# A change to a kernel

A Trainium2 kernel in Tile for eight cores. Each change is traced through the code before it is run; then its result is given, and at the end why.

## The inputs

From the reference program:

~~~python
kernel_name = 'mk_hybrid_d1_jaxref_r8_749510'
~~~

The reference program's inputs, by name, type and shape, before any split over the cores:

~~~text
L0_attn_a_h: bfloat16 [8, 512, 128]
L0_attn_a_Wl: bfloat16 [128, 128]
L0_attn_a_Wr: bfloat16 [128, 128]
L0_attn_a_att_l: bfloat16 [1, 16]
L0_attn_a_att_r: bfloat16 [1, 16]
L0_attn_a_Wf: bfloat16 [128, 128]
L0_attn_a_ln_gamma: bfloat16 [128]
L0_attn_a_ln_beta: bfloat16 [128]
L0_attn_b_Wq: bfloat16 [128, 128]
L0_attn_b_Wk: bfloat16 [128, 128]
L0_attn_b_Wv: bfloat16 [128, 128]
L0_attn_b_Wo: bfloat16 [128, 128]
L0_attn_b_bo: bfloat16 [128]
L0_ffn_router_w: bfloat16 [8, 128]
L0_ffn_w1: bfloat16 [8, 128, 512]
L0_ffn_w2: bfloat16 [8, 512, 128]
~~~

## The kernel

This version passes the check below.

~~~python
import numpy as np
import concourse.bass as bass
from concourse import mybir
F32 = mybir.dt.float32
BF16 = mybir.dt.bfloat16
U32 = mybir.dt.uint32
I32 = mybir.dt.int32
ACT = mybir.ActivationFunctionType
ALU = mybir.AluOpType
AX = mybir.AxisListType
P = 128
EPS = 1e-5
SHIFT, LO, TINY, BIG = 50.0, 1e-30, 1e-37, 1e30
BOUND = ((SHIFT + 81.0) / (128.0 * 8.0 ** -0.5)) ** 8
def input_shard_spec():
    return {"L0_attn_a_h": (("core_a", "core_b", "hbm"), None, None)}
def _consts():
    import ml_dtypes
    bf = ml_dtypes.bfloat16
    p = np.arange(P)
    ident = np.eye(P)
    upper = (p[:, None] < p[None, :]).astype(np.float32)
    incl = upper + ident
    ones = np.ones((P, P))
    block = (p[:, None] // 16 == p[None, :] // 16).astype(np.float32)
    rep16 = (p[:, None] == p[None, :] % 16).astype(np.float32)
    diag = (p[:, None] <= p[None, :]).astype(np.float32)
    off = (p[:, None] > p[None, :]).astype(np.float32)
    sel = (((p[:, None] // 8) % 4) == np.arange(4)[None, :]).astype(np.float32)
    thr = np.broadcast_to(1024.0 * np.arange(9)[None, :], (P, 9))
    iota = np.broadcast_to(np.arange(8.0)[None, :], (P, 8))
    a1 = np.concatenate([ident, block, ones, rep16], 1).astype(bf)
    head = (p[:, None] // 8 == p[None, :] // 8).astype(np.float32)
    a2 = np.concatenate([head, upper, incl, diag, off, -30000.0 * (1 - diag), -30000.0 * (1 - off)], 1).astype(bf)
    f = np.concatenate([sel, thr, iota, np.full((P, 1), EPS), np.ones((P, 1)), ident], 1).astype(np.float32)
    dim = 8
    inv = 1.0 / 10000.0 ** (np.arange(0, dim, 2, dtype=np.float32) / dim)
    fr = np.arange(512, dtype=np.float32)[:, None] * inv[None, :].astype(np.float32)
    emb = np.concatenate([fr, fr], -1)
    cos, sin = np.cos(emb).T, np.sin(emb).T
    sgn = np.where(np.arange(8) < 4, -1.0, 1.0)[:, None]
    cosT = np.tile(cos, (16, 1))
    sinT = np.tile(sin * sgn, (16, 1))
    sc = 8.0 ** -0.5
    cs = np.concatenate([cosT * sc, sinT * sc, cosT, sinT], 1).astype(bf)
    r, e = np.arange(64) // 8, np.arange(64) % 8
    base = np.stack([(e[:, None] < np.arange(8)) | ((e[:, None] == np.arange(8)) & (r[:, None] < k)) for k in range(8)])
    return a1, a2, f, cs, base.astype(np.float32)
def kernel(tc, ins, outs):
    nc = tc.nc
    out = outs[0]
    x_d = ins["L0_attn_a_h"]
    consts = _consts()
    a1_d, a2_d, f_d, cs_d, base_d = (nc.inline_tensor(v, name=f"c_{i}") for i, v in enumerate(consts))
    with (
        tc.sbuf_pool(name="cst", bufs=1) as cst,
        tc.sbuf_pool(name="wk", bufs=2) as wk,
        tc.sbuf_pool(name="hp", bufs=10) as hp,
        tc.psum_pool(name="pb", bufs=2) as pb,
        tc.psum_pool(name="py", bufs=2) as py,
        tc.psum_pool(name="ps", bufs=2) as ps,
    ):
        uid = [0]
        def nm(s):
            uid[0] += 1
            return f"{s}_{uid[0]}"
        def C(shape, dt, name):
            return cst.tile(shape, dt, name=nm(name))
        def B(shape, dt, name):
            return pb.tile(shape, dt, name=nm(name), tag="b")
        def Y(shape, dt, name):
            return py.tile(shape, dt, name=nm(name), tag="y")
        def S(shape, dt, name):
            return ps.tile(shape, dt, name=nm(name), tag="s")
        def load(eng, shape, src, name, dt=BF16):
            t = C(shape, dt, name)
            eng.dma_start(out=t[:], in_=src)
            return t
        nc.scalar.preload_act_table_set("natural_log_exp_and_others")
        x_sb = C([P, 4, P], BF16, "x_sb")
        nc.sync.dma_start(out=x_sb[:].rearrange("p (a b) d -> p a b d", b=2), in_=x_d[0].rearrange("(a p b) d -> p a b d", a=2, b=2))
        wr_raw = load(nc.scalar, [P, P], ins["L0_attn_a_Wr"][:, :], "wr_raw")
        ca = load(nc.sync, [P, 4 * P], a1_d[:, :], "ca")
        ident, block, ones, rep16 = (ca[:, i * P:(i + 1) * P] for i in range(4))
        att16 = load(nc.scalar, [16, 1], ins["L0_attn_a_att_r"][:, :].rearrange("o d -> d o"), "att16")
        wf_raw = load(nc.sync, [P, P], ins["L0_attn_a_Wf"][:, :], "wf_raw")
        cf = load(nc.sync, [P, consts[2].shape[1]], f_d[:, :], "cf", F32)
        sel4, thr, iota, one1 = cf[:, 0:4], cf[:, 4:13], cf[:, 13:21], cf[:, 22:23]
        identf = cf[:, 23:23 + P]
        epsc = C([P, 1], F32, "epsc")
        nc.vector.memset(epsc[:], EPS)
        rw_raw = load(nc.sync, [8, P], ins["L0_ffn_router_w"][:, :], "rw_raw")
        gam = load(nc.sync, [P, P], ins["L0_attn_a_ln_gamma"][:].unsqueeze(0).to_broadcast([P, P]), "gam")
        bet = load(nc.sync, [P, P], ins["L0_attn_a_ln_beta"][:].unsqueeze(0).to_broadcast([P, P]), "bet")
        wq_raw, wk_raw, wv_raw, wo_raw = (load(nc.sync, [P, P], ins["L0_attn_b_" + k][:, :], k) for k in ("Wq", "Wk", "Wv", "Wo"))
        ca2 = load(nc.sync, [P, 7 * P], a2_d[:, :], "ca2")
        w1 = C([P, 8, 512], BF16, "w1")
        w2 = C([P, 8, 4, P], BF16, "w2")
        for n, c in enumerate((0, 4)):
            nc.sync.dma_start(out=w1[:, c:c + 4], in_=ins["L0_ffn_w1"][c:c + 4].rearrange("e d f -> d e f"))
            nc.sync.dma_start(out=w2[:, c:c + 4], in_=ins["L0_ffn_w2"][c:c + 4].rearrange("e (p j) d -> p e j d", j=4))
        head, upper, incl = (ca2[:, i * P:(i + 1) * P] for i in range(3))
        masks, bars = ca2[:, 3 * P:5 * P], ca2[:, 5 * P:7 * P]
        cs = load(nc.sync, [P, 4, 512], cs_d[:, :].rearrange("p (a t) -> p a t", a=4), "cs")
        bo = load(nc.gpsimd, [P, P], ins["L0_attn_b_bo"][:].unsqueeze(0).to_broadcast([P, P]), "bo")
        pid = nc.gpsimd.partition_id()
        before = load(nc.gpsimd, [64, 8], base_d[bass.ds(pid, 1), :, :].rearrange("o p e -> (o p) e"), "before", F32)
        def H(t, a):
            return t[:, 2 * a:2 * a + 2]
        def stats(src, a0, n, mv, by_act=False):
            st = wk.tile([P, 4, 6], F32, name=nm("st"), tag="st")
            for t in range(n):
                nc.vector.bn_stats(st[:, t, :], src[:, a0 + t, :])
            for t in range(n):
                nc.vector.bn_aggr(mv[:, a0 + t, :], st[:, t, :])
            v = mv[:, a0:a0 + n, 1]
            if by_act:
                ln = wk.tile([P, n], F32, name=nm("ln"), tag="ln")
                nc.scalar.activation(ln[:], v, ACT.Ln, bias=epsc[:])
                return nc.scalar.activation(v, ln[:], ACT.Exp, scale=-0.5)
            w = wk.tile([P, n], F32, name=nm("nw_w"), tag="nw_w")
            a = wk.tile([P, n], F32, name=nm("nw_a"), tag="nw_a")
            r = wk.tile([P, n], F32, name=nm("nw_r"), tag="nw_r")
            nc.vector.tensor_scalar(w[:], v, EPS, -0.5, op0=ALU.add, op1=ALU.mult)
            nc.vector.tensor_scalar(r[:].bitcast(I32), w[:].bitcast(I32), -0.5, float(0x5F3759DF - 2**22 - 2**30), op0=ALU.mult, op1=ALU.add)
            for it in range(2):
                for t in range(n):
                    c = slice(t, t + 1)
                    nc.vector.scalar_tensor_tensor(a[:, c], r[:, c], r[:, c], w[:, c], op0=ALU.mult, op1=ALU.mult)
                for t in range(n):
                    c = slice(t, t + 1)
                    nc.vector.scalar_tensor_tensor(v[:, c] if it else r[:, c], a[:, c], 1.5, r[:, c], op0=ALU.add, op1=ALU.mult)
        def normalize(dst, src, mv, a0, n):
            for t in range(a0, a0 + n):
                last = nc.vector.tensor_scalar(dst[:, t, :], src[:, t, :], mv[:, t, 0:1], mv[:, t, 1:2], op0=ALU.subtract, op1=ALU.mult)
            return last
        def transposed(src, name):
            pt = S([P, P], BF16, "pt")
            nc.tensor.transpose(pt[:], src[:], ident)
            w = C([P, P], BF16, name)
            nc.scalar.copy(w[:], pt[:])
            return w
        mv0 = C([P, 4, 2], F32, "mv0")
        stats(x_sb, 0, 4, mv0, by_act=True)
        hn = C([P, 4, P], BF16, "hn")
        normalize(hn, x_sb, mv0, 0, 4)
        WrT = transposed(wr_raw, "WrT")
        attp = S([P, 1], F32, "attp")
        nc.tensor.matmul(attp[:], rep16[0:16, :], att16[:], start=True, stop=True)
        attf = C([P, 1], F32, "attf")
        nc.scalar.copy(attf[:], attp[:])
        Afull = C([P, P], BF16, "Afull")
        nc.scalar.activation(Afull[:], block, ACT.Copy, scale=attf[:, 0:1])
        gp = S([P, P], F32, "gp")
        nc.tensor.matmul(gp[:], wr_raw[:], Afull[:], start=True, stop=True)
        G01 = C([P, P], BF16, "G01")
        nc.scalar.activation(G01[:], gp[:], ACT.Copy, scale=0.01)
        WfT = transposed(wf_raw, "WfT")
        pt = Y([P, 512], BF16, "ptT")
        for t in range(4):
            nc.tensor.transpose(pt[:, t * P:(t + 1) * P], hn[:, t, :], ident)
        hnT = C([P, 512], BF16, "hnT")
        nc.vector.tensor_copy(hnT[:], pt[:])
        frT = Y([P, 512], F32, "frT")
        nc.tensor.matmul(frT[:], WrT[:], hnT[:], start=True, stop=True)
        lk = C([P, 512], BF16, "lk")
        nc.scalar.activation(lk[:], frT[:], ACT.Relu, scale=0.99)
        srT = S([P, 512], F32, "srT")
        nc.tensor.matmul(srT[:], G01[:], hnT[:], start=True, stop=False)
        scored = nc.tensor.matmul(srT[:], Afull[:], lk[:], start=False, stop=True)
        nmax = C([P, 1], F32, "nmax")
        nc.vector.tensor_reduce(nmax[:], srT[:], axis=AX.X, op=ALU.max, negate=True)
        pa = C([P, 512], F32, "pa")
        la = C([P, 1], F32, "la")
        nc.scalar.activation(pa[:], srT[:], ACT.Exp, bias=nmax[:], accum_out=la[:])
        scr = C([P, 512], F32, "scr")
        ctx = C([P, 1], F32, "ctx")
        nc.vector.scalar_tensor_tensor(scr[:], pa[:], 1.0, frT[:], op0=ALU.mult, op1=ALU.mult, accum_out=ctx[:])
        rl = C([P, 1], F32, "rl")
        nc.vector.reciprocal(rl[:], la[:])
        c32 = C([P, 1], F32, "c32")
        chi, clo = C([P, 1], BF16, "chi"), C([P, 1], BF16, "clo")
        nc.vector.tensor_scalar(c32[:], ctx[:], rl[:, 0:1], None, op0=ALU.mult)
        nc.vector.tensor_scalar(chi[:], ctx[:], rl[:, 0:1], None, op0=ALU.mult)
        nc.vector.tensor_tensor(clo[:], c32[:], chi[:], op=ALU.subtract)
        okp = C([P, 1], F32, "okp")
        def rotated(w):
            r = C([P, P], BF16, "rot")
            wv, rv = (t[:].rearrange("p (h u i) -> p h u i", u=2, i=4) for t in (w, r))
            nc.gpsimd.tensor_copy(rv[:, :, 0, :], wv[:, :, 1, :])
            nc.gpsimd.tensor_copy(rv[:, :, 1, :], wv[:, :, 0, :])
            return r
        ws = {}
        g, G = C([P, 2, P], F32, "g"), C([P, 2, P], BF16, "G")
        f = C([P, 2], F32, "f")
        def b_weights():
            for k, raw in (("q", wq_raw), ("ku", wk_raw), ("v", wv_raw), ("o", wo_raw)):
                ws[k] = transposed(raw, "w" + k)
            ws["qr"] = rotated(ws["q"])
            gp = S([P, 2, P], F32, "gp")
            for n, k in enumerate(("q", "ku")):
                nc.tensor.matmul(gp[:, n, :], ws[k][:], ws[k][:], start=True, stop=True)
            nc.scalar.copy(g[:], gp[:])
            nc.gpsimd.tensor_scalar(G[:], g[:], 1e4, -1e4, op0=ALU.min, op1=ALU.max)
            nc.gpsimd.tensor_tensor(G[:], G[:], head.unsqueeze(1).to_broadcast([P, 2, P]), op=ALU.mult)
        def b_norms():
            g2p = S([P, 2, P], F32, "g2p")
            for n in range(2):
                nc.tensor.matmul(g2p[:, n, :], G[:, n, :], G[:, n, :], start=True, stop=True)
            for n in range(2):
                nc.scalar.activation(g[:, n, :], g2p[:, n, :], ACT.Square, accum_out=f[:, n:n + 1])
        def b_bound():
            fb = C([P, 2], BF16, "fb")
            nc.gpsimd.tensor_copy(fb[:], f[:])
            fh_ = S([P, 2], F32, "fhead")
            nc.tensor.matmul(fh_[:], head, fb[:], start=True, stop=True)
            nc.scalar.copy(f[:], fh_[:])
            nc.gpsimd.tensor_scalar(okp[:], f[:, 0:1], f[:, 1:2], BOUND, op0=ALU.mult, op1=ALU.is_le)
        def b_key_weights():
            wk_ok = C([P, P], BF16, "wk_ok")
            nc.gpsimd.tensor_scalar(wk_ok[:], wk_raw[:], okp[:, 0:1], None, op0=ALU.mult)
            ws["k"] = transposed(wk_ok, "wk")
            ws["kr"] = rotated(ws["k"])
        with tc.issue_after(scored.ins):
            b_weights()
        fh = Y([P, P], F32, "fh")
        nc.tensor.matmul(fh[:], chi[:].to_broadcast([P, P]), WfT[:], start=True, stop=False)
        nc.tensor.matmul(fh[:], clo[:].to_broadcast([P, P]), WfT[:], start=False, stop=True)
        xb = C([P, 4, P], F32, "xb")
        nc.gpsimd.tensor_tensor(xb[:], x_sb[:], bet[:].unsqueeze(1).to_broadcast([P, 4, P]), op=ALU.add)
        y = C([P, 4, P], F32, "y")
        z = C([P, 4, P], F32, "z")
        x1 = C([P, 4, P], F32, "x1")
        mv1 = C([P, 4, 2], F32, "mv1")
        def attn_a_y(a):
            for t in (2 * a, 2 * a + 1):
                nc.vector.scalar_tensor_tensor(y[:, t, :], x_sb[:, t, :], mv0[:, t, 1:2], fh[:], op0=ALU.mult, op1=ALU.add)
        def attn_a_tail(a, by_act):
            stats(y, 2 * a, 2, mv1, by_act)
            for t in (2 * a, 2 * a + 1):
                nc.vector.scalar_tensor_tensor(z[:, t, :], y[:, t, :], mv1[:, t, 0:1], gam[:], op0=ALU.subtract, op1=ALU.mult)
            for t in (2 * a, 2 * a + 1):
                nc.vector.scalar_tensor_tensor(x1[:, t, :], z[:, t, :], mv1[:, t, 1:2], xb[:, t, :], op0=ALU.mult, op1=ALU.add)
        rsum = C([8, 1], F32, "rsum")
        rwc = C([8, P], F32, "rwc")
        rwT = C([P, 8], F32, "rwT")
        def router_weights():
            nc.vector.tensor_reduce(rsum[:], rw_raw[:], axis=AX.X, op=ALU.add)
            nc.vector.tensor_scalar(rsum[:], rsum[:], 1.0 / P, None, op0=ALU.mult)
            nc.vector.tensor_scalar(rwc[:], rw_raw[:], rsum[:, 0:1], None, op0=ALU.subtract)
            ptr = S([P, 8], F32, "ptr")
            nc.tensor.transpose(ptr[:], rwc[:], identf[0:8, 0:8])
            nc.vector.tensor_copy(rwT[:], ptr[:])
        def warm(n, after):
            w = B([P, 4, 256], F32, "warm")
            with tc.issue_after(after.ins):
                for i in range(n):
                    nc.tensor.matmul(w[:, i % 4, :], ident, ca[:, 0:256], start=True, stop=True)
        class Moe:
            def __init__(self, x_in, dst):
                self.x_in, self.dst = x_in, dst
                self.mv = C([P, 4, 2], F32, "mv")
                self.xn = C([P, 4, P], BF16, "xn")
                self.xTf = C([P, 4, P], F32, "xTf")
                self.xnT = C([P, 4, P], BF16, "xnT")
                self.top = C([P, 4, 8], F32, "top")
                self.idx = C([P, 4, 8], U32, "idx")
                self.mk = C([P, 4, 2, 8], BF16, "mk")
                self.M = C([P, 4, 8], BF16, "M")
                self.ybf = C([P, 2, 8, 2, P], BF16, "ybf")
                self.D = C([P, 4, 8, P], BF16, "D")
                self.cw = C([P, 4, 8], F32, "cw")
                self.cwb = C([P, 4, 8], BF16, "cwb")
                self.sum = C([P, 4, P], F32, "sum")
            def prep(self, a, by_act=False, fill=False):
                pf = S([P, 2, P], F32, "pf")
                for b in range(2):
                    t_ = nc.tensor.transpose(pf[:, b, :], self.x_in[:, 2 * a + b, :], identf)
                self.rstd = stats(self.x_in, 2 * a, 2, self.mv, by_act)
                if fill:
                    warm(8, t_)
                normalize(self.xn, self.x_in, self.mv, 2 * a, 2)
                pt = S([P, 2, P], BF16, "ptx")
                for b in range(2):
                    t_ = nc.tensor.transpose(pt[:, b, :], self.xn[:, 2 * a + b, :], ident)
                if fill:
                    warm(2, t_)
                nc.vector.tensor_copy(H(self.xnT, a), pt[:])
                nc.vector.tensor_copy(H(self.xTf, a), pf[:])
            def route(self, a):
                lg = S([P, 2, 8], F32, "lg")
                for b in range(2):
                    nc.tensor.matmul(lg[:, b, :], self.xTf[:, 2 * a + b, :], rwT[:], start=True, stop=True)
                for b in range(2):
                    nc.vector.max(self.top[:, 2 * a + b, :], lg[:, b, :])
                for b in range(2):
                    nc.vector.max_index(self.idx[:, 2 * a + b, :], self.top[:, 2 * a + b, :], lg[:, b, :])
                mk = H(self.mk, a)
                nc.vector.tensor_tensor(mk, H(self.idx, a)[:, :, 0:2].unsqueeze(3).to_broadcast([P, 2, 2, 8]),
                                        iota.unsqueeze(1).unsqueeze(1).to_broadcast([P, 2, 2, 8]), op=ALU.is_equal)
                nc.vector.tensor_tensor(H(self.M, a), mk[:, :, 0, :], mk[:, :, 1, :], op=ALU.add)
            def counts(self, ok=None):
                n = P + (2 if ok is not None else 0)
                M = self.M
                cp = S([8, n], F32, "cp")
                for t in range(4):
                    nc.tensor.matmul(cp[:, 0:P], M[:, t, :], ones, start=t == 0, stop=t == 3, skip_group_check=True)
                if ok is not None:
                    nc.tensor.matmul(cp[:, P:n], ones[:, 0:8], ok, start=True, stop=True, skip_group_check=True)
                cnt = C([8, n], F32, "cnt")
                nc.vector.tensor_copy(cnt[:], cp[:])
                allc = C([64, n], F32, "allc")
                with tc.collective(replica_groups=[list(range(8))], shared_outs=[allc[:]], sems=1) as cc:
                    (recv,) = cc.sems
                    inc = cc.remote_dma_broadcast_einops(allc[:], cnt[:], remote_sem=recv, repeat="R p f -> S (R p) f")
                    cc.wait_inc(recv, inc, acquire=[allc[:]])
                rk = S([P, 2, 2, 8], F32, "rk")
                Mv = M[:].rearrange("p (a b) e -> p a b e", b=2)
                def mm(o, l, r, **kw):
                    nc.tensor.matmul(o, l, r, skip_group_check=True, **kw)
                mm(rk[:], upper, Mv[:, :, 1:2, :].to_broadcast([P, 2, 2, 8]), start=True, stop=False)
                mm(rk[:, :, 0, :], upper, Mv[:, :, 0, :], start=False, stop=False)
                mm(rk[:, :, 1, :], incl, Mv[:, :, 0, :], start=False, stop=False)
                for b in range(2):
                    mm(rk[:, 1, :, :], ones, Mv[:, 0, b:b + 1, :].to_broadcast([P, 2, 8]), start=False, stop=False)
                top, wt = self.top, C([P, 4, 2], F32, "wt")
                nc.vector.tensor_tensor(wt[:, :, 0], top[:, :, 0], top[:, :, 1], op=ALU.subtract)
                nc.vector.tensor_tensor(wt[:, :, 0], wt[:, :, 0], self.mv[:, :, 1], op=ALU.mult)
                nc.scalar.activation(wt[:, :, 0], wt[:, :, 0], ACT.Tanh, scale=0.5)
                nc.vector.tensor_scalar(wt[:, :, 1], wt[:, :, 0], -0.5, 0.5, op0=ALU.mult, op1=ALU.add)
                nc.vector.tensor_scalar(wt[:, :, 0], wt[:, :, 0], 0.5, 0.5, op0=ALU.mult, op1=ALU.add)
                mm(rk[:], allc[:, 0:P], before[:].unsqueeze(1).unsqueeze(1).to_broadcast([64, 2, 2, 8]), start=False, stop=True)
                rk4 = rk[:].rearrange("p a b e -> p (a b) e")
                mkr = C([P, 4, 2, 8], F32, "mkr")
                nc.vector.tensor_tensor(mkr[:], self.mk[:], rk4.unsqueeze(2).to_broadcast([P, 4, 2, 8]), op=ALU.mult)
                pos = C([P, 8], F32, "pos")
                nc.vector.tensor_reduce(pos[:], mkr[:].rearrange("p t k e -> p (t k) e"), axis=AX.X, op=ALU.add)
                ge = C([P, 8, 9], F32, "ge")
                nc.vector.tensor_tensor(ge[:], pos[:].unsqueeze(2).to_broadcast([P, 8, 9]), thr.unsqueeze(1).to_broadcast([P, 8, 9]), op=ALU.is_ge)
                oh = C([P, 8, 8], F32, "oh")
                nc.vector.tensor_tensor(oh[:], ge[:, :, 0:8], ge[:, :, 1:9], op=ALU.subtract)
                nc.vector.tensor_tensor(oh[:], oh[:], wt[:].rearrange("p t k -> p (t k)").unsqueeze(2).to_broadcast([P, 8, 8]), op=ALU.mult)
                ohv = oh[:].rearrange("p (t k) c -> p t k c", k=2)
                nc.vector.tensor_tensor(self.cw[:], ohv[:, :, 0, :], ohv[:, :, 1, :], op=ALU.add)
                nc.vector.tensor_copy(self.cwb[:], self.cw[:])
                return allc
            def up(self, a, c):
                hps = B([P, 4, 256], F32, "hps")
                for j in range(4):
                    nc.tensor.matmul(hps[:, j, :], w1[:, c, j::4], H(self.xnT, a).rearrange("p b q -> p (b q)"), start=True, stop=True)
                ht = hp.tile([P, 4, 2, P], BF16, name=nm("ht"), tag="ht")
                self.last = nc.scalar.activation(ht[:].rearrange("p j b q -> p (j b q)"), hps[:].rearrange("p j q -> p (j q)"), ACT.Gelu)
                return ht
            def down(self, a, c, ht, keep, pool):
                if c >= keep:
                    yp = Y([P, 2, P], F32, "yd")
                else:
                    if c % 2 == 0:
                        self.yp = Y([P, 2, 2, P], F32, "yp")
                    yp = self.yp[:, c % 2]
                for b in range(2):
                    for j in range(4):
                        nc.tensor.matmul(yp[:, b, :], ht[:, j, b, :], w2[:, c, j, :], start=j == 0, stop=j == 3)
                d, s = H(self.dst, a), H(self.sum, a)
                if c >= keep:
                    for b in range(2):
                        nc.vector.scalar_tensor_tensor(d[:, b, :] if c == 7 else s[:, b, :], yp[:, b, :], self.cw[:, 2 * a + b, c:c + 1],
                                                       s[:, b, :], op0=ALU.mult, op1=ALU.add)
                elif c % 2:
                    nc.scalar.copy(self.ybf[:, a, c - 1:c + 1], self.yp[:])
                if c == keep - 1:
                    self.gather(a, keep, d if keep == 8 else s, pool)
            def gather(self, a, n, d, pool):
                D = H(self.D, a)
                for b, lo, hi, eng in pool:
                    eng.tensor_tensor(D[:, b, lo:hi], ident.unsqueeze(1).to_broadcast([P, hi - lo, P]),
                                      self.cwb[:, 2 * a + b, lo:hi].unsqueeze(2).to_broadcast([P, hi - lo, P]), op=ALU.mult)
                acc = S([P, 2, P], F32, "acc")
                for b in range(2):
                    for c in range(n):
                        nc.tensor.matmul(acc[:, b, :], D[:, b, c, :], self.ybf[:, a, c, b, :], start=c == 0, stop=c == n - 1)
                nc.vector.tensor_tensor(d, acc[:], H(self.x_in, a), op=ALU.add)
            def work(self, a, keep, pool):
                return [(lambda c=c: self.up(a, c), lambda ht, c=c: self.down(a, c, ht, keep, pool)) for c in range(8)]
        x2 = C([P, 4, P], F32, "x2")
        xq = C([P, 4, P], BF16, "xq")
        xqT = C([P, 512], BF16, "xqT")
        qk = C([P, 2, 512], BF16, "qk")
        k4 = C([P, 4, 512], BF16, "k4")
        va = C([P, 4, 16, 9], BF16, "va")
        nc.gpsimd.memset(va[:], 1.0)
        shift = C([P, 1], F32, "shift")
        nc.gpsimd.memset(shift[:], -SHIFT)
        tiny = C([1, P], BF16, "tiny")
        nc.gpsimd.memset(tiny[:], TINY)
        sums = C([1, 32, 9], BF16, "sums")
        nc.gpsimd.memset(sums[:], 0.0)
        nc.gpsimd.memset(sums[:, :, 8], 1.0)
        x2b = C([P, 4, P], F32, "x2b")
        mv2 = C([P, 4, 2], F32, "mv2")
        okb = C([P, 2], F32, "okb")
        okh = C([P, 2], BF16, "okh")
        ready = [None]
        def b_qk(a, wk_, wkr_):
            sl = slice(256 * a, 256 * a + 256)
            pa_ = S([P, 2, 256], F32, "qk_a")
            nc.tensor.matmul(pa_[:, 0, :], ws["q"][:], xqT[:, sl], start=True, stop=True)
            nc.tensor.matmul(pa_[:, 1, :], wk_[:], xqT[:, sl], start=True, stop=True)
            t1 = wk.tile([P, 2, 256], BF16, name=nm("t1"), tag="t1")
            nc.vector.tensor_tensor(t1[:], pa_[:], cs[:, 0:4:2, sl], op=ALU.mult)
            pr_ = S([P, 2, 256], F32, "qk_r")
            nc.tensor.matmul(pr_[:, 0, :], ws["qr"][:], xqT[:, sl], start=True, stop=True)
            nc.tensor.matmul(pr_[:, 1, :], wkr_[:], xqT[:, sl], start=True, stop=True)
            t2 = wk.tile([P, 2, 256], BF16, name=nm("t2"), tag="t2")
            nc.vector.tensor_tensor(t2[:], pr_[:], cs[:, 1:4:2, sl], op=ALU.mult)
            nc.vector.tensor_tensor(qk[:, :, sl], t1[:], t2[:], op=ALU.add)
            for i in range(4):
                ready[0] = nc.vector.tensor_scalar(k4[:, i, sl], qk[:, 1, sl], sel4[:, i:i + 1], None, op0=ALU.mult)
        def b_prep(a, by_act=False):
            stats(x2, 2 * a, 2, mv2, by_act)
            normalize(xq, x2, mv2, 2 * a, 2)
            nc.gpsimd.tensor_tensor(H(x2b, a), H(x2, a), bo[:].unsqueeze(1).to_broadcast([P, 2, P]), op=ALU.add)
            pt = S([P, 2, P], BF16, "ptq")
            for b in range(2):
                nc.tensor.transpose(pt[:, b, :], xq[:, 2 * a + b, :], ident)
            sl = slice(256 * a, 256 * a + 256)
            nc.vector.tensor_copy(xqT[:, sl].rearrange("p (q b) -> p b q", b=2), pt[:])
            b_qk(a, ws["k"], ws["kr"])
            vp = S([P, 2, P], F32, "vp")
            for n in range(2):
                nc.tensor.matmul(vp[:, n, :], xqT[:, (2 * a + n) * P:(2 * a + n + 1) * P], ws["v"][:], start=True, stop=True)
            nc.vector.tensor_copy(va[:, 2 * a:2 * a + 2, :, 0:8], vp[:].rearrange("p n (h d) -> p n h d", d=8))
        def new_op():
            op = Y([P, 2, 16, 9], F32, "op")
            nc.tensor.matmul(op[:].rearrange("p n h d -> p (n h d)"), tiny[:], sums[:].rearrange("o h d -> o (h d)"), start=True, stop=False, skip_group_check=True)
            return op
        def b_attend(a, on_pe):
            op = new_op()
            blocks = [(0, 0, 256), (1, 128, 128)] if a == 0 else [(1, 256, 128), (2, 256, 256), (3, 384, 128)]
            units = []
            for j, q0, nq in blocks:
                per = 512 // nq
                banks = [(j, q0, nq, g, range(i, i + per)) for i in range(0, 4, per) for g in range(4)]
                units += [banks[n:n + 2] for n in range(0, len(banks), 2)]
            last = [None]
            def scores(u):
                sp = B([P, 2, 512], F32, "sp")
                j, q0, nq = u[0][:3]
                m0 = q0 - j * P
                barred = units.index(u) in on_pe
                if barred:
                    for b in range(2):
                        nc.tensor.matmul(sp[:, b, :], ident, bars[:, m0:m0 + nq].unsqueeze(1).to_broadcast([P, 512 // nq, nq]),
                                         start=True, stop=False, skip_group_check=True)
                for n in range(len(u[0][4])):
                    for b, (j, q0, nq, g, hs) in enumerate(u):
                        gs = slice(32 * g, 32 * g + 32)
                        nc.tensor.matmul(sp[:, b, n * nq:(n + 1) * nq], k4[gs, hs[n], j * P:(j + 1) * P], qk[gs, 0, q0:q0 + nq],
                                         start=not barred, stop=True, tile_position=(32 * g, 0), skip_group_check=barred)
                pr = hp.tile([P, 2, 512], BF16, name=nm("pr"), tag="ht")
                last[0] = nc.scalar.activation(pr[:].rearrange("p a q -> p (a q)"), sp[:].rearrange("p a q -> p (a q)"), ACT.Exp, bias=shift[:])
                if barred:
                    return pr
                prv = pr[:].rearrange("p a (n q) -> p (a n) q", q=nq)
                with tc.issue_after(ready[0].ins):
                    nc.vector.tensor_tensor(prv, prv, masks[:, m0:m0 + nq].unsqueeze(1).to_broadcast([P, 1024 // nq, nq]), op=ALU.mult)
                return pr
            def values(u, pr):
                for b, (j, q0, nq, g, hs) in enumerate(u):
                    for n, i in enumerate(hs):
                        for q in range(0, nq, P):
                            qb = (q0 + q) // P - 2 * a
                            h = 4 * g + i
                            nc.tensor.matmul(op[:, qb, h, :], pr[:, b, n * nq + q:n * nq + q + P], va[:, j, h, :],
                                             start=False, stop=True, skip_group_check=True)
            stream([(lambda u=u: scores(u), lambda pr, u=u: values(u, pr)) for u in units])
            return op, last[0]
        def b_attend_safe(a):
            op = new_op()
            neg = C([P, 2, P], F32, "neg")
            nc.vector.tensor_scalar(neg[:, 0, :], upper, BIG, -BIG, op0=ALU.mult, op1=ALU.add)
            nc.vector.tensor_scalar(neg[:, 1, :], upper, -BIG, None, op0=ALU.mult)
            for qb in (2 * a, 2 * a + 1):
                k0 = 1 if qb == 0 else 0
                blocks = range(k0, 2)
                for g in range(4):
                    gs = slice(32 * g, 32 * g + 32)
                    sp = B([P, 4, 2, P], F32, "sps")
                    for i in range(4):
                        nc.tensor.matmul(sp[:, i, k0:2, :], qk[gs, 0, qb * P:(qb + 1) * P], k4[gs, i, (qb - 1 + k0) * P:(qb + 1) * P],
                                         start=True, stop=True, tile_position=(32 * g, 0))
                    sm = wk.tile([P, 4, 2, P], F32, name=nm("sm"), tag="sm")
                    nc.vector.tensor_tensor(sm[:, :, k0:2, :], sp[:, :, k0:2, :], neg[:, k0:2, :].unsqueeze(1).to_broadcast([P, 4, 2 - k0, P]), op=ALU.add)
                    mx = wk.tile([P, 4], F32, name=nm("mx"), tag="mx")
                    nc.vector.tensor_reduce(mx[:], sm[:, :, k0:2, :], axis=AX.XY, op=ALU.max, negate=True)
                    pr = hp.tile([P, 4, 2, P], BF16, name=nm("prs"), tag="ht")
                    pt = S([P, 4, 2, P], BF16, "pts")
                    for i in range(4):
                        nc.scalar.activation(pr[:, i, k0:2, :], sm[:, i, k0:2, :], ACT.Exp, bias=mx[:, i:i + 1])
                        for kb in blocks:
                            nc.tensor.transpose(pt[:, i, kb, :], pr[:, i, kb, :], ident)
                    pk = hp.tile([P, 4, 2, P], BF16, name=nm("pks"), tag="ht")
                    nc.vector.tensor_copy(pk[:, :, k0:2, :], pt[:, :, k0:2, :])
                    for i in range(4):
                        for kb in blocks:
                            h = 4 * g + i
                            nc.tensor.matmul(op[:, qb - 2 * a, h, :], pk[:, i, kb, :], va[:, qb - 1 + kb, h, :],
                                             start=False, stop=True, skip_group_check=True)
            return op
        def b_out(a, op, x3, watch):
            rl2 = wk.tile([P, 2, 16], F32, name=nm("rl2"), tag="rl2")
            nc.vector.reciprocal(rl2[:], op[:, :, :, 8])
            ob = wk.tile([P, 2, P], BF16, name=nm("ob"), tag="ob")
            nc.vector.tensor_tensor(ob[:].rearrange("p n (h d) -> p n h d", d=8), op[:, :, :, 0:8], rl2[:].unsqueeze(3).to_broadcast([P, 2, 16, 8]), op=ALU.mult)
            if watch:
                t = wk.tile([P, 2, 16], F32, name=nm("okt"), tag="okt")
                nc.vector.scalar_tensor_tensor(t[:], op[:, :, :, 8], LO, ones[:, 0:32].rearrange("p (n h) -> p n h", n=2), op0=ALU.is_ge, op1=ALU.mult,
                                               accum_out=okb[:, a:a + 1])
                nc.vector.tensor_tensor(okh[:, a:a + 1], okb[:, a:a + 1], okp[:], op=ALU.mult)
            pt = S([P, 2, P], BF16, "pto")
            for n in range(2):
                nc.tensor.transpose(pt[:, n, :], ob[:, n, :], ident)
            obT = wk.tile([P, 256], BF16, name=nm("obT"), tag="obT")
            nc.vector.tensor_copy(obT[:], pt[:].rearrange("p n q -> p (n q)"))
            pp = S([P, 2, P], F32, "pp")
            for b in range(2):
                nc.tensor.matmul(pp[:, b, :], obT[:, b::2], ws["o"][:], start=True, stop=True)
            nc.vector.tensor_tensor(H(x3, a), pp[:], H(x2b, a), op=ALU.add)
        def stream(work, lag=2):
            held = []
            for first, second in work:
                held.append((second, first()))
                if len(held) > lag:
                    f, r = held.pop(0)
                    f(r)
            for f, r in held:
                f(r)
        def store(x4, a):
            every = C([P, 8, 256], BF16, "every")
            with tc.collective(replica_groups=[list(range(8))], shared_outs=[every[:]], sems=1) as cc:
                (recv,) = cc.sems
                inc = cc.remote_dma_broadcast_einops(every[:], H(x4, a).rearrange("p t d -> p (t d)"), remote_sem=recv, repeat="R p f -> S p R f")
                cc.wait_inc(recv, inc, acquire=[every[:]])
            ov = out[:, :, :].rearrange("r (a p b) d -> a p r (b d)", a=2, b=2)[a]
            nc.sync.dma_start(out=ov[:, 0:4], in_=every[:, 0:4, :])
            nc.scalar.dma_start(out=ov[:, 4:8], in_=every[:, 4:8, :])
        m1 = Moe(x1, x2)
        router_weights()
        attn_a_y(0)
        attn_a_tail(0, True)
        m1.prep(0, True, True)
        with tc.issue_after(m1.rstd.ins):
            nc.scalar.preload_act_table_set("gelu_and_others")
            b_norms()
            attn_a_y(1)
            attn_a_tail(1, False)
            m1.prep(1)
            m1.route(0)
            m1.route(1)
            m1.counts()
            b_bound()
            b_key_weights()
            first = ((0, 0, 8, nc.vector), (1, 0, 6, nc.gpsimd), (1, 6, 8, nc.vector))
            stream(m1.work(0, 8, first))
            b_prep(0)
            stream(m1.work(1, 6, ((0, 0, 6, nc.gpsimd), (1, 0, 6, nc.gpsimd))), 1)
        with tc.issue_after(m1.last.ins):
            nc.scalar.preload_act_table_set("natural_log_exp_and_others")
            b_prep(1)
        x3 = C([P, 4, P], F32, "x3")
        x4 = C([P, 4, P], BF16, "x4")
        m2 = Moe(x3, x4)
        with tc.issue_after(m1.last.ins):
            op0, _ = b_attend(0, (0, 1, 2, 3, 4, 5))
            b_out(0, op0, x3, True)
            m2.prep(0, True)
            m2.rstd0 = m2.rstd
            m2.route(0)
            op1, last = b_attend(1, ())
        b_out(1, op1, x3, True)
        m2.prep(1)
        m2.route(1)
        with tc.issue_after(last.ins), tc.issue_after(m2.rstd0.ins):
            nc.scalar.preload_act_table_set("gelu_and_others")
            allc = m2.counts(okh[:])
            fp = S([1, 2], F32, "fp")
            nc.tensor.matmul(fp[:], one1[0:64, :], allc[:, P:P + 2], start=True, stop=True)
            fs = C([1, 1], F32, "fs")
            fl = C([1, 1], I32, "fl")
            nc.vector.tensor_reduce(fs[:], fp[:], axis=AX.X, op=ALU.add)
            nc.vector.tensor_scalar(fl[:], fs[:], 2.0 * 64 * 32 * P - 0.5, None, op0=ALU.is_lt)
            flag = nc.values_load(fl[0:1, 0:1], min_val=0, max_val=1)
            stream(m2.work(0, 8, first))
            store(x4, 0)
            stream(m2.work(1, 6, ((0, 0, 6, nc.vector), (1, 0, 6, nc.gpsimd))), 1)
            store(x4, 1)
        with tc.If(flag > 0):
            x3s = C([P, 4, P], F32, "x3s")
            x4s = C([P, 4, P], BF16, "x4s")
            m3 = Moe(x3s, x4s)
            kur = rotated(ws["ku"])
            for a in range(2):
                b_qk(a, ws["ku"], kur)
                b_out(a, b_attend_safe(a), x3s, False)
                m3.prep(a)
                m3.route(a)
            m3.counts()
            for a in range(2):
                stream(m3.work(a, 8, first))
                store(x4s, a)
~~~

## The check

Each version is built for the chip and then run in the instruction-level simulator with its race detector on. The run must end, and the outputs must be finite and agree with the reference within bounds. A version can fail by a data race, a semaphore race, a deadlock, NaN or inf, wrong values, a read of memory that it has not written, or a refusal by the build. The simulator fills memory that was never written with NaN and refuses most reads of bytes that still belong to an earlier tile. Tile gives a tile its slot at its first write; tiles of one tag take their slots in the order in which the code first writes them, while other ready work may be reordered; a deadlock over slots is found when the kernel is built. The race detector takes semaphore waits and drains, with what follows from them, as order. Queue order serves between TensorE's matmuls and transposes, except in the row-tile case below; on another engine it does not order a compute instruction's write after an earlier compute instruction's read, whatever the distance. It also counts as data races, when nothing orders them, two engines on one PSUM bank and 32-partition quadrant, reads included; two matmuls from different row tiles of one tiling mode into one bank and quadrant; and two Pool instructions in which different Q7 cores both read or both write the same 16 partitions, the cores being counted from each operand's start partition. A wait on an engine's compute instruction covers its earlier compute instructions. Most reads of SBUF or PSUM bytes last written under another tensor's name are refused, padding included.

## Change 1, to the kernel above

~~~diff
--- before.py
+++ after.py
@@ -183,23 +183,28 @@
         nc.vector.tensor_scalar(c32[:], ctx[:], rl[:, 0:1], None, op0=ALU.mult)
         nc.vector.tensor_scalar(chi[:], ctx[:], rl[:, 0:1], None, op0=ALU.mult)
         nc.vector.tensor_tensor(clo[:], c32[:], chi[:], op=ALU.subtract)
-        okp = C([P, 1], F32, "okp")
+        okp, selok = C([P, 1], F32, "okp"), C([P, 4], F32, "selok")
         def rotated(w):
             r = C([P, P], BF16, "rot")
-            wv, rv = (t[:].rearrange("p (h u i) -> p h u i", u=2, i=4) for t in (w, r))
+            wv, rv = (t.rearrange("p (h u i) -> p h u i", u=2, i=4) for t in (w, r[:]))
             nc.gpsimd.tensor_copy(rv[:, :, 0, :], wv[:, :, 1, :])
             nc.gpsimd.tensor_copy(rv[:, :, 1, :], wv[:, :, 0, :])
-            return r
+            return r[:]
         ws = {}
         g, G = C([P, 2, P], F32, "g"), C([P, 2, P], BF16, "G")
         f = C([P, 2], F32, "f")
         def b_weights():
-            for k, raw in (("q", wq_raw), ("ku", wk_raw), ("v", wv_raw), ("o", wo_raw)):
-                ws[k] = transposed(raw, "w" + k)
-            ws["qr"] = rotated(ws["q"])
+            pt = S([P, 4, P], BF16, "ptw")
+            wT = C([P, 4, P], BF16, "wT")
+            for n, (k, raw) in enumerate((("q", wq_raw), ("k", wk_raw), ("v", wv_raw), ("o", wo_raw))):
+                nc.tensor.transpose(pt[:, n, :], raw[:], ident)
+                ws[k] = wT[:, n, :]
+            nc.scalar.copy(wT[:], pt[:])
+            for k in "qk":
+                ws[k + "r"] = rotated(ws[k])
             gp = S([P, 2, P], F32, "gp")
-            for n, k in enumerate(("q", "ku")):
-                nc.tensor.matmul(gp[:, n, :], ws[k][:], ws[k][:], start=True, stop=True)
+            for n, k in enumerate(("q", "k")):
+                nc.tensor.matmul(gp[:, n, :], ws[k], ws[k], start=True, stop=True)
             nc.scalar.copy(g[:], gp[:])
             nc.gpsimd.tensor_scalar(G[:], g[:], 1e4, -1e4, op0=ALU.min, op1=ALU.max)
             nc.gpsimd.tensor_tensor(G[:], G[:], head.unsqueeze(1).to_broadcast([P, 2, P]), op=ALU.mult)
@@ -216,11 +221,7 @@
             nc.tensor.matmul(fh_[:], head, fb[:], start=True, stop=True)
             nc.scalar.copy(f[:], fh_[:])
             nc.gpsimd.tensor_scalar(okp[:], f[:, 0:1], f[:, 1:2], BOUND, op0=ALU.mult, op1=ALU.is_le)
-        def b_key_weights():
-            wk_ok = C([P, P], BF16, "wk_ok")
-            nc.gpsimd.tensor_scalar(wk_ok[:], wk_raw[:], okp[:, 0:1], None, op0=ALU.mult)
-            ws["k"] = transposed(wk_ok, "wk")
-            ws["kr"] = rotated(ws["k"])
+            nc.gpsimd.tensor_scalar(selok[:], sel4, okp[:, 0:1], None, op0=ALU.mult)
         with tc.issue_after(scored.ins):
             b_weights()
         fh = Y([P, P], F32, "fh")
@@ -272,13 +273,15 @@
                 self.cw = C([P, 4, 8], F32, "cw")
                 self.cwb = C([P, 4, 8], BF16, "cwb")
                 self.sum = C([P, 4, P], F32, "sum")
-            def prep(self, a, by_act=False, fill=False):
+            def lead(self, a, by_act=False, fill=False):
                 pf = S([P, 2, P], F32, "pf")
                 for b in range(2):
                     t_ = nc.tensor.transpose(pf[:, b, :], self.x_in[:, 2 * a + b, :], identf)
-                self.rstd = stats(self.x_in, 2 * a, 2, self.mv, by_act)
+                (nc.scalar.copy if by_act else nc.vector.tensor_copy)(H(self.xTf, a), pf[:])
                 if fill:
                     warm(8, t_)
+            def prep(self, a, by_act=False, fill=False):
+                self.rstd = stats(self.x_in, 2 * a, 2, self.mv, by_act)
                 normalize(self.xn, self.x_in, self.mv, 2 * a, 2)
                 pt = S([P, 2, P], BF16, "ptx")
                 for b in range(2):
@@ -286,7 +289,6 @@
                 if fill:
                     warm(2, t_)
                 nc.vector.tensor_copy(H(self.xnT, a), pt[:])
-                nc.vector.tensor_copy(H(self.xTf, a), pf[:])
             def route(self, a):
                 lg = S([P, 2, 8], F32, "lg")
                 for b in range(2):
@@ -401,21 +403,21 @@
         okb = C([P, 2], F32, "okb")
         okh = C([P, 2], BF16, "okh")
         ready = [None]
-        def b_qk(a, wk_, wkr_):
+        def b_qk(a, sel):
             sl = slice(256 * a, 256 * a + 256)
             pa_ = S([P, 2, 256], F32, "qk_a")
-            nc.tensor.matmul(pa_[:, 0, :], ws["q"][:], xqT[:, sl], start=True, stop=True)
-            nc.tensor.matmul(pa_[:, 1, :], wk_[:], xqT[:, sl], start=True, stop=True)
+            nc.tensor.matmul(pa_[:, 0, :], ws["q"], xqT[:, sl], start=True, stop=True)
+            nc.tensor.matmul(pa_[:, 1, :], ws["k"], xqT[:, sl], start=True, stop=True)
             t1 = wk.tile([P, 2, 256], BF16, name=nm("t1"), tag="t1")
             nc.vector.tensor_tensor(t1[:], pa_[:], cs[:, 0:4:2, sl], op=ALU.mult)
             pr_ = S([P, 2, 256], F32, "qk_r")
-            nc.tensor.matmul(pr_[:, 0, :], ws["qr"][:], xqT[:, sl], start=True, stop=True)
-            nc.tensor.matmul(pr_[:, 1, :], wkr_[:], xqT[:, sl], start=True, stop=True)
+            nc.tensor.matmul(pr_[:, 0, :], ws["qr"], xqT[:, sl], start=True, stop=True)
+            nc.tensor.matmul(pr_[:, 1, :], ws["kr"], xqT[:, sl], start=True, stop=True)
             t2 = wk.tile([P, 2, 256], BF16, name=nm("t2"), tag="t2")
             nc.vector.tensor_tensor(t2[:], pr_[:], cs[:, 1:4:2, sl], op=ALU.mult)
             nc.vector.tensor_tensor(qk[:, :, sl], t1[:], t2[:], op=ALU.add)
             for i in range(4):
-                ready[0] = nc.vector.tensor_scalar(k4[:, i, sl], qk[:, 1, sl], sel4[:, i:i + 1], None, op0=ALU.mult)
+                ready[0] = nc.vector.tensor_scalar(k4[:, i, sl], qk[:, 1, sl], sel[:, i:i + 1], None, op0=ALU.mult)
         def b_prep(a, by_act=False):
             stats(x2, 2 * a, 2, mv2, by_act)
             normalize(xq, x2, mv2, 2 * a, 2)
@@ -425,10 +427,10 @@
                 nc.tensor.transpose(pt[:, b, :], xq[:, 2 * a + b, :], ident)
             sl = slice(256 * a, 256 * a + 256)
             nc.vector.tensor_copy(xqT[:, sl].rearrange("p (q b) -> p b q", b=2), pt[:])
-            b_qk(a, ws["k"], ws["kr"])
+            b_qk(a, selok)
             vp = S([P, 2, P], F32, "vp")
             for n in range(2):
-                nc.tensor.matmul(vp[:, n, :], xqT[:, (2 * a + n) * P:(2 * a + n + 1) * P], ws["v"][:], start=True, stop=True)
+                nc.tensor.matmul(vp[:, n, :], xqT[:, (2 * a + n) * P:(2 * a + n + 1) * P], ws["v"], start=True, stop=True)
             nc.vector.tensor_copy(va[:, 2 * a:2 * a + 2, :, 0:8], vp[:].rearrange("p n (h d) -> p n h d", d=8))
         def new_op():
             op = Y([P, 2, 16, 9], F32, "op")
@@ -524,7 +526,7 @@
             nc.vector.tensor_copy(obT[:], pt[:].rearrange("p n q -> p (n q)"))
             pp = S([P, 2, P], F32, "pp")
             for b in range(2):
-                nc.tensor.matmul(pp[:, b, :], obT[:, b::2], ws["o"][:], start=True, stop=True)
+                nc.tensor.matmul(pp[:, b, :], obT[:, b::2], ws["o"], start=True, stop=True)
             nc.vector.tensor_tensor(H(x3, a), pp[:], H(x2b, a), op=ALU.add)
         def stream(work, lag=2):
             held = []
@@ -548,22 +550,24 @@
         router_weights()
         attn_a_y(0)
         attn_a_tail(0, True)
+        m1.lead(0, True, True)
         m1.prep(0, True, True)
         with tc.issue_after(m1.rstd.ins):
             nc.scalar.preload_act_table_set("gelu_and_others")
             b_norms()
             attn_a_y(1)
             attn_a_tail(1, False)
-            m1.prep(1)
+            m1.lead(1)
             m1.route(0)
             m1.route(1)
             m1.counts()
+            m1.prep(1)
             b_bound()
-            b_key_weights()
             first = ((0, 0, 8, nc.vector), (1, 0, 6, nc.gpsimd), (1, 6, 8, nc.vector))
-            stream(m1.work(0, 8, first))
-            b_prep(0)
-            stream(m1.work(1, 6, ((0, 0, 6, nc.gpsimd), (1, 0, 6, nc.gpsimd))), 1)
+            work = m1.work(0, 8, first)
+            work += [(lambda: b_prep(0), lambda r: None)]
+            work += m1.work(1, 6, ((0, 0, 6, nc.gpsimd), (1, 0, 6, nc.gpsimd)))
+            stream(work)
         with tc.issue_after(m1.last.ins):
             nc.scalar.preload_act_table_set("natural_log_exp_and_others")
             b_prep(1)
@@ -573,16 +577,18 @@
         with tc.issue_after(m1.last.ins):
             op0, _ = b_attend(0, (0, 1, 2, 3, 4, 5))
             b_out(0, op0, x3, True)
+            m2.lead(0)
             m2.prep(0, True)
             m2.rstd0 = m2.rstd
             m2.route(0)
             op1, last = b_attend(1, ())
         b_out(1, op1, x3, True)
-        m2.prep(1)
+        m2.lead(1)
         m2.route(1)
         with tc.issue_after(last.ins), tc.issue_after(m2.rstd0.ins):
             nc.scalar.preload_act_table_set("gelu_and_others")
             allc = m2.counts(okh[:])
+            m2.prep(1)
             fp = S([1, 2], F32, "fp")
             nc.tensor.matmul(fp[:], one1[0:64, :], allc[:, P:P + 2], start=True, stop=True)
             fs = C([1, 1], F32, "fs")
@@ -598,10 +604,10 @@
             x3s = C([P, 4, P], F32, "x3s")
             x4s = C([P, 4, P], BF16, "x4s")
             m3 = Moe(x3s, x4s)
-            kur = rotated(ws["ku"])
             for a in range(2):
-                b_qk(a, ws["ku"], kur)
+                b_qk(a, sel4)
                 b_out(a, b_attend_safe(a), x3s, False)
+                m3.lead(a)
                 m3.prep(a)
                 m3.route(a)
             m3.counts()
~~~

### Trace

1. The diff, hunk by hunk.
- Weights: adds `selok` [P,4] F32. `rotated` takes and returns access patterns. `b_weights` puts four transposes in one tag "s" tile `ptw` [P,4,P] BF16 and makes one copy into `wT`. Key "ku" becomes "k".
- `b_bound` also writes `selok`; `b_key_weights` goes.
- `Moe.prep` is split: `lead` does the `pf` transposes, the `xTf` copy and `warm(8)`; `prep` does the stats, `normalize`, `xn` transposes and `xnT`.
- `b_qk` takes `sel`; `ws[...]` loses its `[:]`.
- m1 order: `lead(1)`, `route(0)`, `route(1)`, `counts()`, then `prep(1)`. One `stream(work)` now holds half 0, `b_prep(0)` and half 1.
- m2: `lead(1)`, `route(1)`, `counts(okh[:])`, then `prep(1)`.
- Safe branch: `b_qk(a, sel4)`, and `m3.lead(a)` before `m3.prep(a)`.

2. Merged weight transposes. `ptw` is 4 × 128 × 2 = 1024 bytes per partition, inside one 2 KiB bank. The transposes are 2-byte, unit step and even length, each run starting on a 4-byte boundary, and none accumulates; the PSUM page says a bf16 transpose lands each element at its own address in that form. ScalarE copies `pt` to `wT`, all 512 columns written, before `rotated(ws[k])` reads slices of `wT`. In `rotated`, u = 0 and u = 1 together fill all 128 columns of `r`. All names match: q, k, v, o, qr, kr. No stale key is read: "ku" and "wk_ok" appear nowhere after the change.

3. `selok`. Is the Pool instruction legal, and is `okp` ordered? `sel4` and `okp` are both SBUF F32. The Pool write of `okp` and the following read start at partition 0, so core k reads the 16 partitions that it wrote itself, and Tile tracks the dependency anyway. `b_bound()` is issued before the stream that calls `b_prep(0)`, so `b_qk(a, selok)` has a written operand. Scaling `k4` by okp instead of Wk gives the same zero keys when okp is 0. The `okp` product in `okh` remains.

4. `lead`. `pf` is 2 × 128 × 4 = 1024 bytes. Each half's `xTf` is written by ScalarE or VectorE before `route` reads `self.xTf[:, 2 * a + b, :]`. For m1, lead(0) and lead(1) precede route(0) and route(1), and lead(1) follows `attn_a_tail(1, False)`, which writes x1[:, 2:4]. Routing needs nothing from `xn`. This part holds.

5. `counts()` before `prep(1)`. What does `counts` read besides `M`, `top` and `mk`? The unchanged line is
`nc.vector.tensor_tensor(wt[:, :, 0], wt[:, :, 0], self.mv[:, :, 1], op=ALU.mult)`.
The range is t = 0..3 of `self.mv` [P,4,2]. Writers of `mv`: only `stats(self.x_in, 2 * a, 2, self.mv, by_act)`, through `bn_aggr(mv[:, a0 + t, :], ...)` and the inverse root into column 1. In m1, prep(0) has written t = 0, 1. The call for a = 1 sits in `m1.prep(1)`, now after `m1.counts()`. `lead(1)` does not call `stats`. `attn_a_tail(1)` writes `mv1`, a different tile.

6. Could the scheduler run the later stats first? Tile records dependencies from the order of the code: the read in `counts` comes first, so prep(1)'s write is a write after read and must wait for it. Thus mv[:, 2:4, 1] is read before any write. `cst` has one buffer and a unique name per tile, so these bytes hold the NaN fill. Tanh, `wt`, `oh` and `cw` for t = 2, 3 all depend on them. m2 repeats this: `m2.prep(1)` follows `m2.counts(okh[:])`.

7. The merged stream, lag 2. The body is `held.append((second, first()))`, then one pop when `len(held) > lag`. Items 0..7 are half 0, item 8 is `b_prep(0)`, items 9..16 half 1.
- Item 0: up(0,0), held = [0]. Item 1: held = [0,1]. Item 2: held = [0,1,2], down(0,0) runs.
- Item 7: up(0,7), held = [5,6,7], down(0,5) runs, leaving [6,7].
- Item 8: `first()` is `b_prep(0)`, called at once with down(0,6) and down(0,7) still held.

8. What does `b_prep(0)` read? `stats(x2, 0, 2, mv2, ...)` runs `bn_stats(st[:, t, :], src[:, a0 + t, :])` on x2[:, 0:2]. Who writes those bytes? With keep = 8, `if c >= keep` never holds for half 0, so the only writer is `gather(0, 8, d, pool)` under `if c == keep - 1`, that is, inside down(0,7). down(0,7) runs after item 10's up. So `x2` is read before any write to any part of it; it does not yet even have a slot by the rule that a tile gets one at its first write. The former code drained `stream(m1.work(0, 8, first))` before `b_prep(0)`, which had that order.

9. Remaining places. `xnT` for half 1 is written by prep(1) before the stream, so up(1, c) reads written bytes. The tag "ht" pool has 10 slots against at most three held. `yp` pairs survive the crossing, since downs still run in order. In the safe branch, prep(a) for both halves precedes `m3.counts()`, so `m3.mv` is complete there. PSUM tag use stays at one bank per "s" tile.

10. Weighing. Two certain faults of one kind stand on every schedule: `counts` reads mv[:, 2:4, 1] unwritten, in m1 and m2, and `b_prep(0)` reads `x2` ahead of its only writer. How the builder words a read of a tile without a slot is not shown; a build refusal or a NaN report would be the same defect seen elsewhere. The forecast is a failure by a read of memory that was never written.

Verdict before the run: it reads memory that it has not written, or goes out of bounds (chance of passing: 2 in 100).

### Result

The version read memory that it had not written, or went out of bounds.

~~~text
concourse.bass_interp.WorkerFailure: Worker process crashed during simulation: 1 (exit code 1), 2 (exit code 1), 3 (exit code 1), 4 (exit code 1), 5 (exit code 1), 6 (exit code 1), 7 (exit code 1), 8 (exit code 1)
Worker 1 raised RuntimeError: Attempt to read data for sbuf tensor x2_67_259 (id: 62) accessed memory that's uninitialized
(The other workers' errors are in this exception's `raised`, and on stderr.)
~~~

## Trying a fix

Step 8 found the reported fault: the uninitialized read of `x2_67_259` is `b_prep(0)` reading `x2` before `down(0,7)`. Steps 5 and 6 found the same slip in `mv`. The repair defers `b_prep(0)` to the item's second half and computes the statistics in `lead`, before `counts`.

~~~diff
--- before.py
+++ after.py
@@ -279,8 +279,8 @@
                     t_ = nc.tensor.transpose(pf[:, b, :], self.x_in[:, 2 * a + b, :], identf)
                 (nc.scalar.copy if by_act else nc.vector.tensor_copy)(H(self.xTf, a), pf[:])
+                self.rstd = stats(self.x_in, 2 * a, 2, self.mv, by_act)
                 if fill:
                     warm(8, t_)
             def prep(self, a, by_act=False, fill=False):
-                self.rstd = stats(self.x_in, 2 * a, 2, self.mv, by_act)
                 normalize(self.xn, self.x_in, self.mv, 2 * a, 2)
                 pt = S([P, 2, P], BF16, "ptx")
@@ -566,5 +566,5 @@
             first = ((0, 0, 8, nc.vector), (1, 0, 6, nc.gpsimd), (1, 6, 8, nc.vector))
             work = m1.work(0, 8, first)
-            work += [(lambda: b_prep(0), lambda r: None)]
+            work += [(lambda: None, lambda r: b_prep(0))]
             work += m1.work(1, 6, ((0, 0, 6, nc.gpsimd), (1, 0, 6, nc.gpsimd)))
             stream(work)
@@ -578,5 +578,5 @@
             op0, _ = b_attend(0, (0, 1, 2, 3, 4, 5))
             b_out(0, op0, x3, True)
-            m2.lead(0)
+            m2.lead(0, True)
             m2.prep(0, True)
             m2.rstd0 = m2.rstd
~~~

With lag 2, `down(0,7)` is popped after `up(1,0)` and `b_prep(0)` after `up(1,1)`, so `x2[:, 0:2]` is written. Both `lead` calls fill `mv` before `counts`. `m2.lead(0, True)` keeps `m2.rstd0` an instruction rather than `None`. At most three items are held against ten `ht` slots, and bank use is unchanged. The remaining risk is a fault in slots or ordering that the crash hid; it looks small. Chance of passing: 88 in 100.

The patched version passed the check.

The pass shows that with the four edits together the check met no unwritten read. No run tested the `mv` edits alone, and the patched version was not run on a chip. Both defects are cured by placing each read after its writer in the code. Given up: the half 1 statistics no longer come after `counts` in the code, and `b_prep(0)` follows two ups of half 1. `by_act` in `prep` now does nothing and could go.

## Why change 1 failed

Tile takes dependencies from the order of the code, so a read placed ahead of its only writer makes that writer wait for it. The check then refuses the read, because the bytes were never written. In the first kernel `stream(m1.work(0, 8, first))` drained its held items before `b_prep(0)`, and `stats` ran inside `m1.prep(1)` and `m2.prep(1)`, ahead of `counts`.

A chip would be harmed: by the code's order, `xq`, `xqT` and `x2b` would come from whatever SBUF held (not run).

The trace in hindsight. The forecast was right, and step 8 decided it. One count there is false: "down(0,7) runs after item 10's up". After item 8's first half, held is [6, 7, 8] and down(0,6) pops; item 9 makes held [7, 8, 9] and down(0,7) pops, so it runs after item 9's up. The conclusion stands. The message arises in simulation, which settles the doubt in step 10 about a build refusal. The second fault (steps 5 and 6) is not named by the message and rests on the code. The patched version does not have it: `lead` now runs `stats`, and both halves call it before `counts`.

To carry over. When separate loops are merged into one lagged stream, count how many items pass before the last held second half runs, and check that whatever reads its result runs after that pop, be it the first or the second half of an item. When a function is moved ahead of another, list every tile it reads and who writes each slice.
